# A change to a kernel

A Trainium2 kernel in Tile for eight cores. Each change is traced through the code before it is run; then its result is given, and at the end why.

## The inputs

From the reference program:

~~~python
kernel_name = 'mk_macaron_d1_jaxref_r8_d34b66'
~~~

The reference program's inputs, by name, type and shape, before any split over the cores:

~~~text
L0_attn_hidden_states: bfloat16 [1, 2048, 512]
L0_attn_Wq: bfloat16 [4096, 512]
L0_attn_Wk: bfloat16 [1024, 512]
L0_attn_Wv: bfloat16 [1024, 512]
L0_attn_Wo: bfloat16 [512, 4096]
L0_attn_Wg: bfloat16 [4096, 512]
L0_attn_Win: bfloat16 [32, 512]
L0_attn_dt_bias: bfloat16 [32]
L0_attn_A_log_bias: bfloat16 [32]
L0_attn_gnorm_w: bfloat16 [128]
L0_ffn_router_weight: bfloat16 [64, 512]
L0_ffn_router_bias: bfloat16 [64]
L0_ffn_expert_bias: bfloat16 [64, 512]
~~~

## The kernel

This version passes the check below.

~~~python
import numpy as np
import ml_dtypes
import concourse.bass as bass
import concourse.tile as tile
from concourse import mybir
BF = mybir.dt.bfloat16
F32 = mybir.dt.float32
ACT = mybir.ActivationFunctionType
ALU = mybir.AluOpType
PSUM = bass.MemoryType.PSUM
DRAM = bass.MemoryType.DRAM
GROUPS = [list(range(8))]
CORES = ("core_a", "core_b", "hbm")
P = 128
HID = 512
L = 2048
NCH = 16
NH = 4
from concourse.libnrt import PhysicalAddress
from concourse.replica_groups import get_dma_mask_from_physical
PHYS = {p.to_logical(): p for p in map(PhysicalAddress.from_phys, range(128))}
def input_shard_spec():
    return {
        "L0_attn_Wq": (CORES, None),
        "L0_attn_Wk": (CORES, None),
        "L0_attn_Wv": (CORES, None),
        "L0_attn_Wg": (CORES, None),
        "L0_attn_Win": (CORES, None),
        "L0_attn_dt_bias": (CORES,),
        "L0_attn_A_log_bias": (CORES,),
        "L0_attn_Wo": (None, CORES),
    }
def _tables():
    inv = 1.0 / 10000.0 ** (np.arange(0, P, 2, dtype=np.float32) / P)
    ang = np.arange(L, dtype=np.float32)[None, :] * inv.astype(np.float32)[:, None]
    cos = np.concatenate([np.cos(ang), np.cos(ang)], 0)
    sin = np.concatenate([-np.sin(ang), np.sin(ang)], 0)
    idx = np.arange(P)
    b16 = lambda a: np.ascontiguousarray(a.astype(ml_dtypes.bfloat16))
    sel = np.zeros((P, 8, P), np.float32)
    for n in range(8):
        for s in range(8):
            for t in range(16):
                sel[s * 16 + t, n, n * 16 + t] = 1.0
    return dict(
        cs=b16(np.stack([cos, sin], 1)),
        ident=b16(np.eye(P)),
        ident32=np.eye(P, dtype=np.float32),
        ones=b16(np.full((P, P), 1.0 / P)),
        sel=b16(sel),
        tri=(idx[:, None] <= idx[None, :]).astype(np.float32),
        one32=np.ones((P, P), np.float32),
        mask=np.where(idx[None, :] >= idx[:, None], 0.0, -1e30).astype(np.float32),
    )
def kernel(tc: tile.TileContext, ins: dict, outs: list) -> None:
    from contextlib import ExitStack
    nc = tc.nc
    out = outs[0]
    x_d = ins["L0_attn_hidden_states"]
    with ExitStack() as es:
        const = es.enter_context(tc.tile_pool(name="const", bufs=1))
        big = es.enter_context(tc.tile_pool(name="big", bufs=1))
        work = es.enter_context(tc.tile_pool(name="work", bufs=2))
        small = es.enter_context(tc.tile_pool(name="small", bufs=4))
        psum = es.enter_context(tc.tile_pool(name="psum", bufs=1, space=PSUM))
        dram = es.enter_context(tc.tile_pool(name="dram", bufs=1, space=DRAM))
        def pst(tag, bufs, shape=(P, 512), dt=F32):
            return psum.tile(list(shape), dt, name="ps_" + tag, tag=tag, bufs=bufs)
        ET = mybir.EngineType
        es.enter_context(
            tc.manual_schedule(engines={ET.Activation, ET.PE, ET.DVE, ET.Pool, ET.SP})
        )
        nc.scalar.preload_act_table_set("natural_log_exp_and_others")
        pid = nc.sync.partition_id()
        xv = x_d.rearrange("o (a n r t) h -> (o r) a n t h", a=2, n=8, r=8, t=16)
        xb = []
        for a in range(2):
            t = big.tile([P, HID], BF, name=f"xb{a}", tag="vw", bufs=7)
            nc.sync.dma_start(
                out=t[:],
                in_=xv[bass.ds(pid, 1), a].rearrange("o n t h -> (o n) t h"),
            )
            xb.append(t)
        tab = _tables()
        def load_const(name, dt, q):
            arr = tab[name]
            d = nc.inline_tensor(arr, name=f"c_{name}")
            t = const.tile(list(arr.shape), dt, name=name)
            q.dma_start(out=t[:], in_=d[:])
            return t
        def load_in(name, shape, src, q=nc.sync):
            t = const.tile(shape, BF, name=name)
            q.dma_start(out=t[:], in_=src)
            return t
        def load_w(key, rows):
            nt = rows // P
            tag = {"Wq": "ktok", "Wg": "vtok", "Wo": "gate", "Wv": "vw", "Wk": "vw"}[key]
            t = big.tile([P, nt, HID], BF, name="raw_" + key, tag=tag, bufs={"gate": 4, "vw": 7}.get(tag, 1))
            nc.sync.dma_start(
                out=t[:], in_=ins["L0_attn_" + key].rearrange("(a p) h -> p a h", p=P)
            )
            return t
        ident = load_const("ident", BF, nc.gpsimd)
        rw = load_in("rw", [64, HID], ins["L0_ffn_router_weight"][:, :], nc.scalar)
        rbB = load_in("rbB", [P, 64], ins["L0_ffn_router_bias"][:].partition_broadcast(P))
        eb_raw = load_in("eb_raw", [64, HID], ins["L0_ffn_expert_bias"][:, :])
        eb = const.tile([64, HID], BF, name="eb")
        wv = load_w("Wv", 128)
        win = load_in("raw_Win", [NH, HID], ins["L0_attn_Win"][:, :])
        wk = load_w("Wk", 128)
        wq = load_w("Wq", 512)
        wg = load_w("Wg", 512)
        gw = load_in("gw", [P, 1], ins["L0_attn_gnorm_w"][:].unsqueeze(1))
        alog = load_in("alog", [P, NH], ins["L0_attn_A_log_bias"][:].partition_broadcast(P))
        dtb = load_in("dtb", [P, NH], ins["L0_attn_dt_bias"][:].partition_broadcast(P))
        wo = load_w("Wo", 512)
        tri = load_const("tri", F32, nc.gpsimd)
        one32 = load_const("one32", F32, nc.gpsimd)
        ident32 = load_const("ident32", F32, nc.gpsimd)
        ones = load_const("ones", BF, nc.gpsimd)
        mask = load_const("mask", F32, nc.gpsimd)
        nc.gpsimd.tensor_scalar(eb[:], eb_raw[:], 0.5, None, op0=ALU.mult)
        eps = const.tile([P, 1], F32, name="eps")
        nc.vector.memset(eps[:], 1e-5)
        sl = lambda i: slice(i * P, (i + 1) * P)
        rot = [0]
        def alt(shape=(P, 512), dt=F32):
            tags = [("y", 2), ("s", 1), ("c", 1), ("ss", 1), ("y", 2), ("o", 1)]
            t = tags[rot[0] % 6]
            rot[0] += 1
            return pst(t[0], t[1], shape, dt)
        rwT = const.tile([P, 4, 64], BF, name="rwT")
        rwT32 = const.tile([P, 4, 64], F32, name="rwT32")
        nws = const.tile([P, 64], F32, name="nws")
        id2 = const.tile([P, 64], BF, name="id2")
        neg1 = const.tile([P, P], BF, name="neg1")
        nc.vector.memset(neg1[:], -1.0)
        def w_r():
            pt = alt((P, 4, 64), BF)
            for kt in range(4):
                nc.tensor.transpose(pt[:, kt, :], rw[:, sl(kt)], ident[:64, :64])
            nc.scalar.copy(rwT[:], pt[:])
        def w_r2():
            pn = alt((P, 64))
            for kt in range(4):
                nc.tensor.matmul(
                    pn[:], neg1[:], rwT[:, kt, :], start=kt == 0, stop=kt == 3
                )
            nc.scalar.copy(nws[:], pn[:])
        def ln_stats(src, n=P):
            st = small.tile([P, 6], F32, name="st", tag="st")
            nc.vector.bn_stats(st[:n], src)
            mv = small.tile([P, 2], F32, name="mv", tag="mv")
            nc.vector.bn_aggr(mv[:n], st[:n])
            yield 0
            rs = small.tile([P, 1], F32, name="rs", tag="rs")
            nc.scalar.activation(rs[:n], mv[:n, 1:2], ACT.Ln, bias=eps[:n])
            nc.scalar.activation(rs[:n], rs[:n], ACT.Exp, scale=-0.5)
            return mv, rs
        def normed_T(src, mv, rs, dst, n=P):
            h = work.tile([P, HID], BF, name="h", tag="h")
            nc.vector.tensor_scalar(
                h[:n], src, mv[:n, 0:1], rs[:n], op0=ALU.subtract, op1=ALU.mult
            )
            yield 0
            p = pst("proj", 2, (P, 4, P), BF)
            for kt in range(4):
                nc.tensor.transpose(p[:, kt, :n], h[:n, sl(kt)], ident[:n, :n])
            nc.scalar.copy(
                dst.rearrange("p s k f -> p k s f"),
                p[:].rearrange("p k (s f) -> p k s f", s=2),
            )
        def ffn_steps(src, dst, n=P, ps=None, slow=False, pT=None, centre=False, xtag=None):
            lo = src.dtype == BF
            centre = centre or lo
            pj = ps or (lambda shape=(P, 512), dt=F32: pst("proj", 2, shape, dt))
            p = pT or (alt((P, 4, P), BF) if lo else pj((P, 4, P)))
            idt = ident if lo else ident32
            if pT is None:
                for kt in range(4):
                    nc.tensor.transpose(p[:, kt, :n], src[:, sl(kt)], idt[:n, :n])
            xT = work.tile([P, 4, P], BF if lo else F32, name="xT", tag="xT" if lo else "x2T", bufs=2 if lo else 1)
            nc.scalar.copy(xT[:, :, :n], p[:, :, :n])
            yield 0
            mv, rs = yield from ln_stats(src, n)
            if ps:
                ngm = small.tile([P, 1], F32, name="ngm", tag="ngm")
                nc.vector.tensor_scalar(ngm[:n], mv[:n, 0:1], -1.0, None, op0=ALU.mult)
                xc = work.tile([P, HID], F32, name="xc", tag="lt", bufs=1)
                nc.scalar.activation(xc[:n], src, ACT.Identity, bias=ngm[:n])
            elif centre and not lo:
                xc = work.tile([P, HID], F32, name="xc", tag="lt", bufs=1)
                nc.gpsimd.tensor_scalar(xc[:n], src, mv[:n, 0:1], None, op0=ALU.subtract)
            yield 0
            pl = (alt if lo else pj)((P, 64))
            wt = rwT if lo else rwT32
            for kt in range(4):
                nc.tensor.matmul(
                    pl[:n], xT[:, kt, :n], wt[:, kt, :], start=kt == 0, stop=kt == 3
                )
            yield 1
            lg = small.tile([P, 64], F32, name="lg", tag="lg", bufs=2)
            if lo:
                nc.vector.scalar_tensor_tensor(
                    lg[:n], nws[:n], mv[:n, 0:1], pl[:n], op0=ALU.mult, op1=ALU.add
                )
            nc.vector.scalar_tensor_tensor(
                lg[:n], lg[:n] if lo else pl[:n], rs[:n], rbB[:n], op0=ALU.mult, op1=ALU.add
            )
            m8 = small.tile([P, 8], F32, name="m8", tag="m8")
            nc.vector.max(m8[:n], lg[:n])
            nm = small.tile([P, 1], F32, name="nm", tag="nm")
            nc.vector.tensor_scalar(nm[:n], m8[:n, 0:1], -1.0, None, op0=ALU.mult)
            if slow:
                yield 0
            if lo:
                xc = work.tile([P, HID], F32, name="xc", tag=xtag, bufs=1)
                nc.vector.tensor_scalar(xc[:n], src, mv[:n, 0:1], None, op0=ALU.subtract)
            ex = small.tile([P, 64], F32, name="ex", tag="ex", bufs=2)
            z = small.tile([P, 1], F32, name="z", tag="z")
            if ps:
                nc.scalar.activation(ex[:n], lg[:n], ACT.Exp, bias=nm[:n])
                ez = small.tile([P, 64], F32, name="ez", tag="ez")
                nc.scalar.activation(ez[:n], lg[:n], ACT.Exp, bias=nm[:n], accum_out=z[:n])
            else:
                nc.scalar.activation(ex[:n], lg[:n], ACT.Exp, bias=nm[:n], accum_out=z[:n])
            yield 1
            w = small.tile([P, 64], BF, name="w", tag="w")
            ws = small.tile([P, 1], F32, name="ws", tag="ws")
            nc.vector.scalar_tensor_tensor(
                w[:n], lg[:n], m8[:n, 7:8], ex[:n], op0=ALU.is_ge, op1=ALU.mult,
                accum_out=ws[:n],
            )
            if slow:
                yield 0
            pw = pj((64, P), BF)
            nc.tensor.transpose(pw[:, :n], w[:n], ident[:n, :n])
            s2 = small.tile([P, 1], F32, name="s2", tag="s2")
            nc.vector.reciprocal(s2[:n], z[:n])
            u = small.tile([P, 1], F32, name="u", tag="u")
            nc.vector.scalar_tensor_tensor(
                u[:n], ws[:n], s2[:n], rs[:n], op0=ALU.mult, op1=ALU.mult
            )
            yield 0
            wT = small.tile([64, P], BF, name="wT", tag="wT")
            nc.vector.tensor_copy(wT[:, :n], pw[:, :n])
            yield 0
            halves = (slice(0, 256), slice(256, HID)) if ps else (slice(0, HID),)
            pms = []
            for f in halves:
                pm = pj((P, f.stop - f.start))
                pms.append(pm)
                nc.tensor.matmul(pm[:n], wT[:, :n], eb[:, f], start=True, stop=True)
            t = work.tile([P, HID], F32, name="t", tag="fft", bufs=2)
            if not (ps or centre):
                c = small.tile([P, 1], F32, name="c", tag="c")
                nc.vector.tensor_scalar(
                    c[:n], mv[:n, 0:1], u[:n], -0.5, op0=ALU.mult, op1=ALU.mult
                )
            nc.vector.tensor_scalar(u[:n], u[:n], 0.5, 1.0, op0=ALU.mult, op1=ALU.add)
            if not (ps or centre):
                nc.vector.tensor_scalar(
                    t[:n], src, u[:n], c[:n], op0=ALU.mult, op1=ALU.add
                )
            else:
                if ps:
                    yield 0
                f = halves[0]
                nc.vector.tensor_scalar(
                    t[:n, f], xc[:n, f], u[:n], mv[:n, 0:1], op0=ALU.mult, op1=ALU.add
                )
                for f in halves[1:]:
                    nc.scalar.activation(
                        t[:n, f], xc[:n, f], ACT.Identity, bias=mv[:n, 0:1], scale=u[:n]
                    )
            yield 1
            for pm, f in zip(pms, halves):
                nc.vector.scalar_tensor_tensor(
                    dst[:, f], pm[:n], s2[:n], t[:n, f], op0=ALU.mult, op1=ALU.add
                )
        def exchange(cc, k, dst, src, pattern, repeat):
            kw = dict(repeat=pattern) if repeat else dict(rearrange=pattern)
            inc = cc.remote_dma_broadcast_einops(dst, src, remote_sem=cc.sems[k], **kw)
            cc.wait_inc(cc.sems[k], inc, acquire=[dst])
        evs = [big.tile([P, 2, 8, 4, 64], BF, name=f"ev{a}", tag=f"ev{a}") for a in range(2)]
        every = [big.tile([P, 4, 8, P], BF, name=f"hc{a}", tag=f"hc{a}") for a in range(2)]
        x1 = [big.tile([P, HID], F32, name=f"x1_{a}") for a in range(2)]
        cc1 = es.enter_context(ExitStack())
        ccg = cc1.enter_context(
            tc.collective(replica_groups=GROUPS, shared_outs=[e[:] for e in evs], sems=4)
        )
        def pre(a):
            t = x1[a]
            yield from ffn_steps(xb[a][:], t[:], xtag=("lt", "tmp")[a])
            mv, rs = yield from ln_stats(t[:])
            yield 1
            hn = work.tile([P, 2, 4, 64], BF, name="hn", tag="hn")
            yield from normed_T(t[:], mv, rs, hn[:])
            incs = [
                ccg.remote_dma_broadcast_einops(
                    evs[a][:, i],
                    hn[:, i],
                    remote_sem=ccg.sems[2 * a + i],
                    repeat="R p k f -> S p R k f",
                )
                for i in range(2)
            ]
            for i in range(2):
                ccg.wait_inc(ccg.sems[2 * a + i], incs[i], acquire=[evs[a][:, i]])
            yield 1
        def wT4(dst, srcs, scale=None):
            p = alt((P, 4, P), BF)
            for i, s in enumerate(srcs):
                nc.tensor.transpose(p[:, i, :], s, ident[:])
            if scale is None:
                nc.scalar.copy(dst, p[:])
            else:
                nc.scalar.activation(dst, p[:], ACT.Copy, scale=scale)
        wvT = const.tile([P, 4, 132], BF, name="wvT")
        wkT = const.tile([P, 4, P], BF, name="wkT")
        wgT = const.tile([P, NH, 4, P], BF, name="wgT")
        wqT = const.tile([P, NH, 4, P], BF, name="wqT")
        woT = const.tile([P, NH, HID], BF, name="woT")
        gw32 = const.tile([P, 1], F32, name="gw32")
        nA = const.tile([P, NH], F32, name="nA")
        def w_v():
            wT4(wvT[:, :, 0:P], [wv[:, 0, sl(k)] for k in range(4)])
            pw_ = alt((P, 4, NH), BF)
            for kt in range(4):
                nc.tensor.transpose(pw_[:, kt, :], win[:, sl(kt)], ident[:NH, :NH])
            nc.scalar.copy(wvT[:, :, P : P + NH], pw_[:])
        def w_k():
            wT4(wkT[:], [wk[:, 0, sl(k)] for k in range(4)])
        def w_g(h):
            wT4(wgT[:, h], [wg[:, h, sl(k)] for k in range(4)])
        def w_q(h):
            wT4(wqT[:, h], [wq[:, h, sl(k)] for k in range(4)])
        def w_o(h):
            wT4(
                woT[:, h, :].rearrange("p (a b) -> p a b", a=4),
                [wo[:, k, sl(h)] for k in range(4)],
                gw32[:],
            )
        def hcopy(a):
            for i in range(2):
                for kt in range(4):
                    nc.vector.tensor_copy(
                        every[a][:, kt, 4 * i : 4 * i + 4].rearrange(
                            "p n (r t) -> p n r t", r=8
                        ),
                        evs[a][:, i, :, kt, :].rearrange("p r (n t) -> p n r t", n=4),
                    )
        recv = [big.tile([P, 8, HID], BF, name=f"recv{a}") for a in range(2)]
        gate, qT, qe, vw, dec = {}, {}, {}, {}, {}
        ktok = big.tile([P, NCH, P], BF, name="ktok", tag="ktok")
        vtok = big.tile([P, NCH, P], BF, name="vtok", tag="vtok")
        bcol = big.tile([P, NCH, NH], F32, name="bcol")
        cdec = big.tile([P, NCH, NH], F32, name="cdec")
        wcol = big.tile([P, NCH, NH], F32, name="wcol")
        def grp(g, kt):
            return evs[g // 2][:, g % 2, :, kt, :].rearrange(
                "p r (n t) -> p n r t", n=4
            )
        zt = small.tile([P, NCH, NH], F32, name="zt", tag="zt", bufs=1)
        def v_dt(n2):
            p = alt((P, 2, 256))
            c0 = n2 * 2
            for j in range(2):
                for kt in range(4):
                    nc.tensor.matmul(
                        p[:, j, 0:132],
                        every[c0 // 8][:, kt, c0 % 8 + j, :],
                        wvT[:, kt, :],
                        start=kt == 0,
                        stop=kt == 3,
                    )
            nc.scalar.copy(vtok[:, c0 : c0 + 2, :], p[:, :, 0:P])
            nc.vector.tensor_tensor(
                zt[:, c0 : c0 + 2, :],
                p[:, :, P : P + NH],
                dtb[:].unsqueeze(1).broadcast_to([P, 2, NH]),
                op=ALU.add,
            )
        def dt_chain():
            W = NCH * NH
            s32 = lambda nm: small.tile([P, NCH, NH], F32, name=nm, tag=nm, bufs=1)
            fl = lambda t: t[:].rearrange("p a b -> p (a b)")
            na = s32("na")
            nc.vector.scalar_tensor_tensor(
                na[:], zt[:], -1.0, zt[:], op0=ALU.mult, op1=ALU.min
            )
            nc.scalar.activation(na[:], na[:], ACT.Exp)
            nc.scalar.activation(na[:], na[:], ACT.Ln, bias=1.0)
            dt = s32("dt")
            nc.vector.scalar_tensor_tensor(
                dt[:], zt[:], 0.0, na[:], op0=ALU.max, op1=ALU.add
            )
            g = s32("g")
            nc.vector.tensor_tensor(
                g[:], dt[:], nA[:].unsqueeze(1).broadcast_to([P, NCH, NH]), op=ALU.mult
            )
            nc.vector.tensor_scalar(dt[:], dt[:], 1e-18, None, op0=ALU.max)
            yield
            pg = alt((P, 2, W))
            nc.tensor.matmul(pg[:, 0, :], tri[:], fl(g), start=True, stop=True)
            nc.tensor.matmul(pg[:, 1, :], one32[:], fl(g), start=True, stop=True)
            Gc = s32("Gc")
            nc.vector.tensor_copy(fl(Gc), pg[:, 0, :])
            nc.scalar.activation(dt[:], dt[:], ACT.Ln)
            nc.scalar.activation(fl(cdec), pg[:, 1, :], ACT.Exp)
            yield
            pr = alt((W, P))
            nc.tensor.transpose(pr[:], fl(Gc), ident32[:])
            grow = small.tile([W, P], F32, name="grow", tag="grow", bufs=1)
            nc.vector.tensor_copy(grow[:], pr[:])
            erow = small.tile([W, P], BF, name="erow", tag="erow", bufs=1)
            nc.scalar.activation(erow[:], pr[:], ACT.Exp)
            nc.gpsimd.dma_start(out=gd[:], in_=grow[:])
            nc.gpsimd.dma_start(out=ed[:], in_=erow[:])
            nc.vector.tensor_tensor(bcol[:], dt[:], Gc[:], op=ALU.subtract)
            wl = s32("wl")
            nc.vector.tensor_tensor(fl(wl), pg[:, 1, :], fl(bcol), op=ALU.add)
            nc.scalar.activation(wcol[:], wl[:], ACT.Exp)
        gd = dram.tile([NCH * NH, P], F32, name="gd")
        ed = dram.tile([NCH * NH, P], BF, name="ed")
        def fetch(pair, which, store, q=nc.sync):
            if pair >= NCH // 2:
                return
            src = (gd, ed)[which]
            rs = slice(pair * 8, pair * 8 + 8)
            t = work.tile(
                [P, 8 * P], (F32, BF)[which], name=("Gb", "eGb")[which], tag=("Gb", "eGb")[which]
            )
            q.dma_start(
                out=t[:], in_=src[rs, :].rearrange("a b -> (a b)").partition_broadcast(P)
            )
            store[pair] = t[:].rearrange("p (n h i) -> p n h i", n=2, h=NH)
        def gate_mm(g, h, early=True):
            if g not in gate:
                gate[g] = big.tile([P, NH, 512], BF, name="gate", tag="gate", bufs=4)
            p = alt() if early else pst("proj", 2)
            for kt in range(4):
                nc.tensor.matmul(
                    p[:], wgT[:, h, kt, :], grp(g, kt), start=kt == 0, stop=kt == 3
                )
            sg = work.tile([P, 512], F32, name="sg", tag=("lt", "tmp")[h % 2], bufs=1)
            nc.scalar.activation(sg[:], p[:], ACT.Tanh, scale=0.5)
            return g, h, p, sg
        def gate_mul(g, h, p, sg):
            nc.vector.scalar_tensor_tensor(
                gate[g][:, h, :], sg[:], 1.0, p[:], op0=ALU.add, op1=ALU.mult
            )
        def gate_unit(g, h):
            gate_mul(*gate_mm(g, h))
        def qk_unit(g, h, early=False):
            if g not in qT:
                qT[g] = big.tile([P, NH + 1, 512], BF, name="qT", tag="qT", bufs=3)
            raw = work.tile([P, 512], BF, name="raw", tag="raw", bufs=4)
            sw = work.tile([P, 512], BF, name="sw", tag="sw", bufs=4)
            p = alt() if early else pst("proj", 2)
            for kt in range(4):
                w = wkT[:, kt, :] if h == 4 else wqT[:, h, kt, :]
                nc.tensor.matmul(p[:], w, grp(g, kt), start=kt == 0, stop=kt == 3)
            nc.scalar.copy(raw[:], p[:])
            nc.sync.dma_start(out=sw[0:64], in_=raw[64:128])
            nc.sync.dma_start(out=sw[64:128], in_=raw[0:64])
            return g, h, raw, sw
        def rope(unit):
            g, h, raw, sw = unit
            gs = slice(g * 512, (g + 1) * 512)
            nc.vector.tensor_tensor(raw[:], raw[:], cs_t[:, 0, gs], op=ALU.mult)
            nc.vector.tensor_tensor(sw[:], sw[:], cs_t[:, 1, gs], op=ALU.mult)
            nc.vector.tensor_tensor(qT[g][:, h, :], raw[:], sw[:], op=ALU.add)
        def k_transpose(g):
            p = pst("proj", 2, (P, 4, P), BF)
            for j in range(4):
                nc.tensor.transpose(p[:, j, :], qT[g][:, NH, sl(j)], ident[:])
            nc.vector.tensor_copy(ktok[:, g * 4 : g * 4 + 4, :], p[:])
        Gbs, eGbs, gms = {}, {}, {}
        def p_gm(c):
            if c >= NCH:
                return
            gm = work.tile([P, NH, P], F32, name="gm", tag="gm")
            nc.gpsimd.tensor_tensor(
                gm[:],
                Gbs[c // 2][:, c % 2],
                mask[:].unsqueeze(1).broadcast_to([P, NH, P]),
                op=ALU.add,
            )
            gms[c] = gm
        def a_dec(c):
            if c >= NCH:
                return
            gm = gms.pop(c)
            dec[c] = big.tile([P, NH, P], BF, name="dec", tag="dec", bufs=5)
            for h in range(NH):
                nc.scalar.activation(
                    dec[c][:, h, :], gm[:, h, :], ACT.Exp, bias=bcol[:, c, h : h + 1]
                )
        def p_vw(c):
            if c >= NCH - 1:
                return
            vw[c] = big.tile([P, NH, P], BF, name="vw", tag="vw", bufs=7)
            nc.gpsimd.tensor_tensor(
                vw[c][:],
                vtok[:, c, :].unsqueeze(1).broadcast_to([P, NH, P]),
                wcol[:, c, :].unsqueeze(2).broadcast_to([P, NH, P]),
                op=ALU.mult,
            )
        def p_qe(c):
            if c >= NCH:
                return
            if c > 0:
                qe[c] = big.tile([P, NH, P], BF, name="qe", tag="qe", bufs=3)
                (nc.gpsimd if c >= 13 else nc.vector).tensor_tensor(
                    qe[c][:],
                    qT[c // 4][:, 0:NH, sl(c % 4)],
                    eGbs[c // 2][:, c % 2],
                    op=ALU.mult,
                )
        state = {}
        def t_scores(c):
            if c >= NCH:
                return
            cs = sl(c % 4)
            qt = qT[c // 4]
            ps = pst(*(("s", 1) if c else ("proj", 2)), (P, NH, P))
            nc.tensor.matmul(ps[:], qt[:, NH, cs], qt[:, 0:NH, cs], start=True, stop=True)
            state["s", c] = ps
        def v_sd(c):
            if c >= NCH:
                return
            sd = work.tile([P, NH, P], BF, name="sd", tag="sd")
            nc.vector.tensor_tensor(sd[:], state.pop(("s", c))[:], dec[c][:], op=ALU.mult)
            state["sd", c] = sd
        def t_y(c):
            py = pst("y", 2, (P, NH, P))
            nc.tensor.matmul(
                py[:], vtok[:, c, :], state.pop(("sd", c))[:], start=True, stop=c == 0
            )
            if c > 0:
                sb = state["S"]
                for h in range(NH):
                    nc.tensor.matmul(
                        py[:, h, :], sb[:, h, :], qe[c][:, h, :], start=False, stop=h == NH - 1
                    )
            state["py", c] = py
        def t_cs(c):
            if c >= NCH - 1:
                return
            pc = pst("c", 1, (P, NH, P))
            nc.tensor.matmul(pc[:], ktok[:, c, :], vw[c][:], start=True, stop=True)
            state["pc"] = pc
        def p_S(c):
            if c >= NCH - 1 or c == 0:
                return
            tmp = work.tile([P, NH, P], F32, name="tmp", tag="tmp", bufs=1)
            nc.gpsimd.tensor_tensor(
                tmp[:],
                state["S"][:],
                cdec[:, c, :].unsqueeze(2).broadcast_to([P, NH, P]),
                op=ALU.mult,
            )
            state["tmp"] = tmp
        def v_S(c):
            if c >= NCH - 1:
                return
            pc = state.pop("pc")
            sb = work.tile([P, NH, P], BF, name="sb", tag="sb")
            if c == 0:
                nc.vector.tensor_copy(sb[:], pc[:])
            else:
                nc.vector.tensor_tensor(sb[:], pc[:], state.pop("tmp")[:], op=ALU.add)
            state["S"] = sb
        def a_sq(c):
            sq = work.tile([P, NH, P], BF, name="sq", tag="sq")
            nc.scalar.activation(sq[:], state["py", c][:], ACT.Square)
            state["sq", c] = sq
        def v_yg(c):
            yg = work.tile([P, NH, P], BF, name="yg", tag="yg", bufs=3)
            nc.vector.tensor_tensor(
                yg[:], state.pop(("py", c))[:], gate[c // 4][:, :, sl(c % 4)], op=ALU.mult
            )
            state["yg", c] = yg
        def t_ss(c):
            pss = pst("ss", 1, (P, NH, P))
            nc.tensor.matmul(
                pss[:], ones[:], state.pop(("sq", c))[:], start=True, stop=True
            )
            state["ss", c] = pss
        def a_ln(c):
            lt = work.tile([P, NH, P], F32, name="lt", tag="lt", bufs=1)
            nc.scalar.activation(lt[:], state.pop(("ss", c))[:], ACT.Ln, bias=eps[:])
            state["lt", c] = lt
        def a_rr(c):
            lt = state.pop(("lt", c))
            rr = work.tile([P, NH, P], BF, name="rr", tag="rr")
            nc.scalar.activation(rr[:], lt[:], ACT.Exp, scale=-0.5)
            state["rr", c] = rr
        def v_yn(c):
            if c < 0:
                return
            yg = state["yg", c]
            rr = state.pop(("rr", c))
            for f in (slice(0, 2), slice(2, 4)) if c == NCH - 1 else (slice(0, 4),):
                nc.vector.tensor_tensor(yg[:, f], yg[:, f], rr[:, f], op=ALU.mult)
        def t_o(c):
            if c < 0:
                return
            yg = state.pop(("yg", c))
            po = pst({NCH - 1: "c", NCH - 2: "s"}.get(c, "o"), 1)
            for h in range(NH):
                nc.tensor.matmul(
                    po[:], yg[:, h, :], woT[:, h, :], start=h == 0, stop=h == NH - 1
                )
            state["po", c] = po
        def a_ob(c):
            if c < 0:
                return
            if c % 2 == 0 and c < NCH - 2:
                state["o"] = work.tile([P, 2, HID], BF, name="ob", tag="ob")
            nc.scalar.copy(state["o"][:, c % 2, :], state.pop(("po", c))[:])
        def send(c, lone=False):
            if c < 0 or (c % 2 == 0 and not lone):
                return
            n = c % 8
            lo = n if lone else n - 1
            exchange(
                cc,
                c - 6 if lone else c // 2,
                recv[c // 8][:, lo : n + 1, :],
                state["o"][:, lo % 2 : n % 2 + 1, :],
                "R (S t) c f -> S (R t) c f",
                False,
            )
        ov = out.rearrange("o (a n r t) h -> (o a) n t r h", a=2, n=8, r=8, t=16)
        def finish_steps(a, n0, n1, res, k, ps=None, off=0, brk=(1, 3, 5, 7)):
            np_ = (n1 - n0) * 16
            pT = None
            if ps:
                pa = ps()
                nc.tensor.matmul(
                    pa[:np_], id2[:, off:], res, start=True, stop=False,
                    skip_group_check=True,
                )
                pT = ps((P, 4, P))
                for kt in range(4):
                    nc.tensor.matmul(
                        pT[:, kt, :np_],
                        res[:, sl(kt)],
                        id2[:, off:],
                        start=kt == 0,
                        stop=False,
                        skip_group_check=True,
                    )
                yield 0
            else:
                pa = pst("proj", 2)
            new = []
            for n in range(n0, n1):
                nc.tensor.matmul(
                    pa[:np_],
                    sel[:, n - n0, :np_],
                    recv[a][:, n, :],
                    start=n == n0 and not ps,
                    stop=n == n1 - 1,
                    skip_group_check=bool(ps),
                )
                new.append(n)
                if n not in brk:
                    continue
                if ps:
                    for m in new:
                        for kt in range(4):
                            nc.tensor.matmul(
                                pT[:, kt, :np_],
                                recv[a][:, m, sl(kt)],
                                sel[:, m - n0, :np_],
                                start=False,
                                stop=m == n1 - 1 and kt == 3,
                                skip_group_check=True,
                            )
                new = []
                yield 0
            if ps:
                x2 = pa
            else:
                x2 = work.tile([P, HID], F32, name="x2", tag="x2", bufs=2)
                nc.vector.tensor_tensor(x2[:np_], pa[:np_], res, op=ALU.add)
            yield 1
            ob = work.tile([P, HID], BF, name="fo", tag="fo", bufs=2)
            yield from ffn_steps(x2[:np_], ob[:np_], np_, ps, k == 0, pT, k == 1)
            yield 0
            if k in (0, 1, 2):
                parts = (slice(0, 256), slice(256, HID)) if ps else (slice(0, HID),)
                for arm in tc.SwitchCoreId([mybir.EngineType.Pool, mybir.EngineType.SP], n=128):
                    mine, root = arm.logical % 8, PHYS[arm.logical - arm.logical % 8]
                    for i, f in enumerate(parts):
                        cc.remote_dma(
                            fin[a][n0 * 16 : n1 * 16, mine, f],
                            ob[:np_, f],
                            remote_sem=cc.sems[10 + k + i],
                            pid=root.pnc,
                            routing_id=root.rid,
                            dma_engine_mask=get_dma_mask_from_physical(arm.pa.phys, root.phys),
                        )
                    if mine == 0:
                        inc = 0
                        for r in range(8):
                            peer = PHYS[arm.logical + r]
                            inc += bin(get_dma_mask_from_physical(peer.phys, root.phys)).count("1")
                        for i, f in enumerate(parts):
                            cc.wait_inc(cc.sems[10 + k + i], inc, acquire=[fin[a][n0 * 16 : n1 * 16, :, f]])
                        for n in range(n0, n1):
                            nc.sync.dma_start(out=ov[a, n], in_=fin[a][n * 16 : (n + 1) * 16])
                yield 1
                return
            for i, f in enumerate((slice(0, 256), slice(256, HID)) if ps else (slice(0, HID),)):
                exchange(
                    cc, 10 + k + i, fin[a][n0 * 16 : n1 * 16, :, f], ob[:np_, f],
                    "R p f -> S p R f", True,
                )
            yield 1
            for n in range(n0, n1):
                if (k == 0 and n in (2, 5)) or (k == 1 and n == 3):
                    yield 1
                q = (nc.sync, nc.scalar, nc.gpsimd)[0 if k == 2 or n < (2, 3)[k] else 2]
                q.dma_start(out=ov[a, n], in_=fin[a][n * 16 : (n + 1) * 16])
            yield 1
        pend = []
        def U(g, h):
            pend.append(qk_unit(g, h, True))
        def R():
            if pend:
                rope(pend.pop(0))
        gates = [(g, h) for g in range(4) for h in range(NH)]
        def ng(n=1):
            for _ in range(n):
                gate_unit(*gates.pop(0))
        def warm():
            p = pst("proj", 2)
            nc.tensor.matmul(
                p[:], ident[:], wkT[:].rearrange("p a b -> p (a b)"), start=True, stop=True
            )
        held = {}
        G_ = dict(A=pre(0), B=pre(1))
        W_ = dict(r=w_r, n=w_r2, v=w_v, k=w_k)
        for w_ in """
            r A1 n A2 A3 A4 B1 B2 A5 B3 A6 A7 A8 v k Q0 A9 Q1 B4 D D A10 E0 E1 A11 A12 c B5
            q2 D D B6 B7 q3 B8 g0 g1 B9 B10 U4 g2 U0 B11 B12 h g3
        """.split():
            if w_[0] in "AB":
                next(G_[w_[0]], None)
            elif w_[0] == "q":
                w_q(int(w_[1]))
            elif w_[0] == "g":
                w_g(int(w_[1]))
            elif w_[0] == "D":
                warm()
            elif w_[0] == "U":
                U(0, int(w_[1]))
            elif w_[0] == "Q":
                n = int(w_[1])
                qp = alt((P, 4, P), BF)
                for i in range(4):
                    nc.tensor.transpose(qp[:, i, :], wq[:, n, sl(i)], ident[:])
                held[n] = qp
            elif w_[0] == "E":
                n = int(w_[1])
                nc.scalar.copy(wqT[:, n], held.pop(n)[:])
            elif w_ == "c":
                cs_t = load_const("cs", BF, nc.gpsimd)
            elif w_[0] == "h":
                hcopy(0)
            else:
                W_[w_]()
        nc.gpsimd.tensor_tensor(id2[:], ident[:, :64], ident[:, 64:], op=ALU.add)
        nc.gpsimd.tensor_scalar(nws[:], nws[:], 1.0 / HID, None, op0=ALU.mult)
        nc.gpsimd.tensor_tensor(
            rwT32[:], rwT[:], nws[:].unsqueeze(1).to_broadcast([P, 4, 64]), op=ALU.add
        )
        nc.vector.tensor_scalar(gw32[:], gw[:], 0.5, None, op0=ALU.mult)
        nc.scalar.activation(nA[:], alog[:], ACT.Exp)
        nc.vector.tensor_scalar(nA[:], nA[:], -1.0, None, op0=ALU.mult)
        cc1.close()
        for n2 in range(4):
            v_dt(n2)
        U(0, 1)
        U(0, 2)
        hcopy(1)
        R()
        for n2 in range(4, 8):
            v_dt(n2)
        sel = load_const("sel", BF, nc.sync)
        fin = [
            big.tile([P, 8, HID], BF, name=f"fin{a}", tag=f"hc{a}") for a in range(2)
        ]
        cc = es.enter_context(
            tc.collective(
                replica_groups=GROUPS,
                shared_outs=[t[:] for t in recv + fin],
                sems=14,
            )
        )
        va = dt_chain()
        next(va)
        U(0, 3)
        w_o(0)
        w_o(1)
        w_o(2)
        next(va)
        R()
        U(1, 4)
        list(va)
        w_o(3)
        R()
        U(1, 0)
        R()
        fetch(0, 0, Gbs, nc.gpsimd)
        fetch(0, 1, eGbs, nc.gpsimd)
        U(1, 1)
        R()
        U(1, 2)
        R()
        U(1, 3)
        R()
        nc.scalar.preload_act_table_set("exp_and_others")
        p_gm(0)
        p_gm(1)
        ng(1)
        ng(1)
        k_transpose(0)
        fetch(1, 0, Gbs)
        fetch(1, 1, eGbs)
        ng(1)
        R()
        ng(2)
        a_dec(0)
        ng(1)
        R()
        a_dec(1)
        ng(1)
        R()
        p_gm(2)
        p_qe(0)
        p_qe(1)
        p_gm(3)
        fetch(2, 0, Gbs)
        fetch(2, 1, eGbs)
        p_vw(0)
        p_vw(1)
        ng(1)
        R()
        k_transpose(1)
        U(2, 4)
        ng(1)
        a_dec(2)
        p_gm(4)
        p_vw(2)
        ng(2)
        a_dec(3)
        p_gm(5)
        p_vw(3)
        fetch(3, 0, Gbs)
        R()
        ng(2)
        a_dec(4)
        p_vw(4)
        p_vw(5)
        ng(2)
        t_scores(0)
        v_sd(0)
        ng(1)
        nc.scalar.preload_act_table_set("natural_log_exp_and_others")
        U(2, 0)
        units = [(2, 1), (2, 2), (2, 3)] + [(3, h) for h in (4, 0, 1, 2, 3)]
        fa = finish_steps(0, 0, 8, x1[0][:], 0)
        fa_at = {(8, 0): 1, (8, 1): 1, (9, 1): 1, (10, 0): 1, (10, 1): 1, (11, 0): 2,
                 (11, 1): 1, (12, 2): 1, (12, 0): 1, (12, 1): 1, (13, 0): 1, (13, 1): 1, (14, 0): 1,
                 }
        def fa_step(c, i):
            for _ in range(fa_at.get((c, i), 0)):
                next(fa, None)
        done_k = [2]
        def split_x1():
            xs = work.tile([P, 2, HID], BF, name="xs", tag="gm")
            nc.gpsimd.tensor_copy(xs[64:128, 0], x1[1][64:128])
            nc.gpsimd.tensor_tensor(
                xs[64:128, 1], x1[1][64:128], xs[64:128, 0], op=ALU.subtract
            )
            nc.sync.dma_start(out=xs[0:64, 0], in_=xs[64:128, 1])
            return xs
        for c in range(NCH - 1):
            t_y(c)
            t_scores(c + 1)
            t_cs(c)
            fa_step(c, 2)
            t_o(c - 2)
            p_S(c)
            a_sq(c)
            a_dec(c + 5)
            v_sd(c + 1)
            v_S(c)
            v_yn(c - 1)
            fa_step(c, 0)
            t_ss(c)
            a_ob(c - 2)
            a_ln(c)
            if c < NCH - 2:
                a_rr(c)
            v_yg(c)
            if pend:
                u = pend.pop(0)
                rope(u)
                if u[1] == 4:
                    done_k.append(u[0])
            if units:
                u = units.pop(0)
                pend.append(qk_unit(*u))
            if done_k and c % 4 == 2:
                k_transpose(done_k.pop(0))
            p_qe(c + 2)
            p_vw(c + 6)
            p_gm(c + 6)
            send(c - 2, c >= 14)
            if c % 2 == 0:
                if c:
                    fetch(c // 2 + 2, 1, eGbs)
                fetch(c // 2 + 4, 0, Gbs)
            fa_step(c, 1)
            if c == NCH - 6:
                xs = split_x1()
        ptags = [0]
        def palt(shape=(P, 512), dt=F32):
            t = [("s", 1), ("y", 2), ("c", 1), ("y", 2), ("ss", 1)][ptags[0] % 5]
            ptags[0] += 1
            return pst(t[0], t[1], shape, dt)
        fc = finish_steps(1, 5, 8, xs[:, 0], 2, palt, 16, (5, 6, 7))
        ops = dict(y=t_y, sq=a_sq, rr=a_rr, ss=t_ss, ln=a_ln, o=t_o, yn=v_yn, yg=v_yg)
        for w_ in """
            y15 sq15 rr14 A Bi B ss15 ln15 rr15 A A B B o13 yn14 B b13 B o14 yg15 yn15 B b14 B o15 A C1 B b15 A B C2 B B C3 B B A C3 C4 C5 C6 C7 C8 C9 C10 B C11 C12 C13 C14 C15 B C16
        """.split():
            name = w_.rstrip("0123456789")
            n = int(w_[len(name) :] or 0)
            if w_ == "Bi":
                fb = finish_steps(1, 0, 5, x1[1][0:80], 1, brk=(1, 3, 4))
            elif name == "A":
                next(fa, None)
            elif name == "B":
                next(fb, None)
            elif name == "C":
                next(fc, None)
            elif name == "b":
                if n == 14:
                    state["o"] = work.tile([P, 2, HID], BF, name="ob", tag="ob")
                a_ob(n)
                send(n, True)
            else:
                ops[name](n)
        list(fb)
        list(fc)
~~~

## The check

Each version is built for the chip and then run in the instruction-level simulator with its race detector on. The run must end, and the outputs must be finite and agree with the reference within bounds. A version can fail by a data race, a semaphore race, a deadlock, NaN or inf, wrong values, a read of memory that it has not written, or a refusal by the build. The simulator fills memory that was never written with NaN and refuses most reads of bytes that still belong to an earlier tile. Tile gives a tile its slot at its first write; tiles of one tag take their slots in the order in which the code first writes them, while other ready work may be reordered; a deadlock over slots is found when the kernel is built.

## Change 1, to the kernel above

~~~diff
--- before.py
+++ after.py
@@ -938,7 +938,7 @@
         fc = finish_steps(1, 5, 8, xs[:, 0], 2, palt, 16, (5, 6, 7))
         ops = dict(y=t_y, sq=a_sq, rr=a_rr, ss=t_ss, ln=a_ln, o=t_o, yn=v_yn, yg=v_yg)
         for w_ in """
-            y15 sq15 rr14 A Bi B ss15 ln15 rr15 A A B B o13 yn14 B b13 B o14 yg15 yn15 B b14 B o15 A C1 B b15 A B C2 B B C3 B B A C3 C4 C5 C6 C7 C8 C9 C10 B C11 C12 C13 C14 C15 B C16
+            y15 sq15 rr14 A Bi B ss15 ln15 rr15 A A B B o13 yn14 B b13 B o14 B yg15 yn15 B b14 B o15 A C1 b15 B A B C2 B B C3 B B A C3 C4 C5 C6 C7 C8 C9 C10 B C11 C12 C13 C14 C15 B C16
         """.split():
             name = w_.rstrip("0123456789")
             n = int(w_[len(name) :] or 0)
~~~

### Trace

1. The diff has one hunk, in the tail's order string. A `B` is added between `o14` and `yg15`, and `C1 B b15 A B` becomes `C1 b15 B A B`. Every `next(fb)` from the sixth on therefore comes earlier. It touches tag `proj` in PSUM, `lt`, `x2`, `fft`, `fo` and small tiles in SBUF, `fin[1][0:80]`, and `cc.sems[11]`. No shape or index changes.

2. The steps of `fb` (k=1, rows 0 to 4, `brk=(1, 3, 4)`, ps None) are:
   - B1 to B3 are matmuls on `recv[1]` n=0,1, then 2,3, then 4. B4 is the `x2` add.
   - B5 is the transposes and `xT`, B6 `bn_stats`, B7 `rs` and `xc`, B8 `pl`, B9 `lg` and `ex`.
   - B10 is `w` and `pw`, B11 `wT`, B12 `pm` and `t`, B13 the result, B14 the sends.

   Before, B6 ran after `yn15`, B7 after `b14`, B8 after `C1`, B9 before `C2`, and B14 after the token `C10`. Now B6 follows `o14`, B7 `yn15`, B8 `b14`, B9 `b15`, B10 comes before `C2`, B11 and B12 follow it, and B13 and B14 follow the first `C3`.

3. Is any `recv` row read before its send is traced? B3 reads n=4, which is c=12. The loop at c=14 calls `send(12, True)`. B1 to B5 do not move. C's second to fourth steps read n=5,6,7, sent at `b13`, `b14` and `b15`, with `b15` before `C2`. No read precedes its `acquire`.

4. Can `proj` (2 slots) form a cycle? `fa_at` sums to 14, so the first tail `A` is step 15 and allocates its `pm`. The writes in order are A15 pm (slot 0), B1 pa (1), B5 p (0), B8 pl (1), B10 pw (0), B12 pm (1).
   - The releases are A16's final add before B5, B4's add before B8, B5's `xT` copy before B10, and B9's read of `pl` before B12.
   - C takes its PSUM from `palt` (s, y, c, y, ss, s), so it never competes here.

   Each release stands earlier in written order than the claim.

5. Does B7 take `lt` (bufs=1) too early? `xc` is written by `nc.gpsimd.tensor_scalar(xc[:n], src, mv[:n, 0:1]...`. The earlier holder is `a_ln(15)`, read by `rr15`, which is well ahead. B12 reads `xc` last, and C's own `lt` tile comes at its eighth step. B12 stands after `C2`, so the slot is free by then.

6. Do the new neighbours wait on something later in the same queue?
   - VectorE: B6 precedes `yg15` and needs only `x2` from B4.
   - ScalarE: B7's `Ln` and `Exp` precede `a_ob(14)` and need `mv` from B6.
   - GpSimd: `xc` precedes send 14 and needs `x2`, `mv` and the release by `rr15`.
   - TensorE: B8 precedes `o15` and needs `xT` from B5, plus `rwT32`. B10's transpose precedes C's n=5 matmuls and needs `w` from VectorE, itself fed by B9's ScalarE `ex`.
   - B9 after `b15` needs `pl`, `rs`, `nm`.

   Every producer comes earlier in the order. The Trainium skill's Vector engine page says a same-engine read after write still needs a semaphore; the semaphores come from the traced tile accesses, which are unchanged.

7. Small-tile rotation: `lg`, `ex` and `fft` have 2 slots and `st`, `mv`, `rs`, `w` have 4. Per tag, A writes first, then B, then C, as before. `fo` has two slots, and C's use waits for A's send to finish reading. No rotation gets a new order.

8. The larger move is B14: its core switch on Pool and SP now precedes C's n=7 step. On core 0, `cc.wait_inc(cc.sems[11], ...)` waits for every peer's B14. Could a peer need something core 0 issues later? A peer's B14 depends on `recv[1]` rows 0 to 4, sent by c=14, and sends 13 to 15 are also written before B14. C's steps up to its own send use TensorE, ScalarE and VectorE: with `ps`, `xc` is on ScalarE, and no DMA is issued. Nothing a peer waits for sits behind the block.

9. Does the early block disturb semaphores or `fin`? k=0 uses sem 10, k=1 sem 11, k=2 sems 12 and 13; sends 13 to 15 use 7 to 9. The order A17, B14, C's send is kept, and `fin[1]` rows 0 to 79 are disjoint from C's 80 to 127. The wait for send 15 is traced before the block and its TensorE reader after it. A17 already stands that way between send 12 and B3, and the block names only Pool and SP.

10. Surplus `B` tokens use `next(G, None)` style calls, `next(fb, None)`, which tolerate the exhausted generator. The riskiest new access is B14's early wait, closed by `b15` and all recv sends preceding it. The forecast is a pass with unchanged arithmetic.

Verdict before the run: it passes the check (chance of passing: 90 in 100).

### Result

The version passed the check.

## Why change 1 passed

A near version deadlocked:

~~~text
concourse.bass_interp.DeadlockException: Deadlock detected!
Tile xc_2164 (needed by I-2165, InstActivation from kernel.py::190) is waiting for a slot of tag 'lt' of pool 'work' (bufs=1); all of that tag's slots are held by xc_2121.
If the tiles on a line above must be live at the same time, raise bufs= for their tag or give some of them another tag.
Core 0, ins I-2188, InstActivation from kernel.py::222 deadlocked waiting for instruction I-2165, InstActivation from kernel.py::190 to start in instruction I-2188
Core 0, ins I-2190, InstActivation from kernel.py::224 deadlocked waiting for instruction I-2188, InstActivation from kernel.py::222 to start in instruction I-2190
[cut]
~~~

From that version to this one:

~~~diff
--- before.py
+++ after.py
@@ -939,5 +939,5 @@
         ops = dict(y=t_y, sq=a_sq, rr=a_rr, ss=t_ss, ln=a_ln, o=t_o, yn=v_yn, yg=v_yg)
         for w_ in """
-            y15 sq15 rr14 A Bi B ss15 ln15 rr15 A A B B o13 yn14 B b13 o14 yg15 yn15 b14 o15 B A C1 b15 B A B C2 B C3 C3 C4 B C5 C6 C7 B C8 C9 C10 B C11 C12 C13 C14 C15 B C16 B A
+            y15 sq15 rr14 A Bi B ss15 ln15 rr15 A A B B o13 yn14 B b13 B o14 B yg15 yn15 B b14 B o15 A C1 b15 B A B C2 B B C3 B B A C3 C4 C5 C6 C7 C8 C9 C10 B C11 C12 C13 C14 C15 B C16
         """.split():
             name = w_.rstrip("0123456789")
~~~

The easiest place to break was the single `work` slot of tag `lt` (`bufs=1`). `fb` first writes it at its seventh step, `nc.gpsimd.tensor_scalar(xc[:n], src, ...)`, and last reads it at its twelfth, where VectorE computes `t[:n, f]` from `xc[:n, f]`. `fc` claims the same slot at its eighth step, `nc.scalar.activation(xc[:n], src, ACT.Identity, bias=ngm[:n])`.

In the passing string, `C2 B B C3` puts `fb`'s twelfth step before `fc`'s third, so the last reader precedes the next claim by far.

In the near string, the seventh `B` stands before `C2`, but the twelfth follows token `C15`, the sixteenth `C` call because `C3` is written twice. The message says xc_2164 waits for `lt`, held by xc_2121. The first is `fc`'s, since only the `ps` branch writes `xc` with a ScalarE activation; the second is `fb`'s, the only other `xc` that the tail puts in `lt`. The ScalarE exponentials I-2188 and I-2190 stand behind I-2165. VectorE's `fc` work needing them, and its `t` needing `xc`, stand ahead of `fb`'s reader, which would free the slot. That closes the cycle. The rule comes from the message and the kernel's order: one slot's last reader must not be queued behind work that needs the next tile.

On a chip. No chip run of this version is shown, and a pass in the simulator leaves that open.

The trace in hindsight. The forecast was right. Step 5 decided it: `fb`'s last `xc` read is its twelfth step, after `C2`, while `fc` claims `lt` at its eighth.

Step 8 is false in "`cc.wait_inc(cc.sems[11], ...)` waits for every peer's B14". The call only declares a count and holds no engine; what waits is the SP `nc.sync.dma_start(out=ov[a, n], ...)` that reads the acquired `fin[1]` rows. The ordering argument survives. Step 1's list of touched tags leaves out the single-slot `x2T`; `fb` last reads it at its eighth step, which stands before `C1`, and `fc` claims it only at its sixth, so the forecast is not affected.

The build settles the doubts on `proj` and `lt`; the pass settles the one on the earlier core switch for the simulator only. No step rested on left-out lines.

To carry over. When generator steps are interleaved by an order string, count the calls rather than the labels, and check for each `bufs=1` tag that one generator's last reader stands before the other's first write and before in-order engine work that depends on it.
